# A change to a kernel

A Trainium2 kernel in raw Bass. Each change is traced through the code before it is run; then its result is given, and at the end why.

## The inputs

The reference program's inputs, by name, type and shape:

~~~text
x: float32 [32, 128, 512]
cond_1024: float32 [32, 512]
itok_BxS_2_50255: int32 [32, 128]
L0_cond_router_w: float32 [8, 512]
L0_cond_router_t_w: float32 [8, 512]
L0_cond_router_bias: float32 [8]
L0_cond_sw1: float32 [1024, 512]
L0_cond_sw3: float32 [1024, 512]
L0_cond_sw2: float32 [512, 1024]
L0_cond_rw1: float32 [8, 256, 512]
L0_cond_rw2: float32 [8, 512, 256]
L0_ffn_Wp1: float32 [512, 128]
L0_ffn_bp1: float32 [128]
L0_ffn_Wp2: float32 [128, 8]
L0_ffn_bp2: float32 [8]
L0_ffn_W1: float32 [8, 512, 1024]
L0_ffn_b1: float32 [8, 1024]
L0_ffn_W2: float32 [8, 1024, 512]
L0_ffn_b2: float32 [8, 512]
L0_ffn_Wo: float32 [512, 512]
L0_ffn_bo: float32 [512]
L1_cond_time_maa_k: float32 [512]
L1_cond_time_maa_r: float32 [512]
L1_cond_w_recept: float32 [512, 512]
L1_cond_w_key: float32 [16, 512, 1024]
L1_cond_w_value: float32 [16, 1024, 512]
L1_ffn_wf: float32 [512, 512]
L1_ffn_uf: float32 [512, 512]
L1_ffn_bf: float32 [512]
L1_ffn_wi: float32 [512, 512]
L1_ffn_ui: float32 [512, 512]
L1_ffn_bi: float32 [512]
L1_ffn_wc: float32 [512, 512]
L1_ffn_uc: float32 [512, 512]
L1_ffn_bc: float32 [512]
L1_ffn_wo: float32 [512, 512]
L1_ffn_uo: float32 [512, 512]
L1_ffn_bo: float32 [512]
L1_ffn_in_c: float32 [512]
~~~

## The kernel

This version passes the check below. Parts that the changes do not touch are left out, as marked.

~~~python
import concourse.bass as bass
from concourse import mybir
from contextlib import ExitStack
FP32 = mybir.dt.float32
FP32R = mybir.dt.float32r
BF16 = mybir.dt.bfloat16
I32 = mybir.dt.int32
U32 = mybir.dt.uint32
ALU = mybir.AluOpType
ACT = mybir.ActivationFunctionType
AX = mybir.AxisListType.X
P = 128
NB = 32
NTOK = NB * P
D = 512
DC = D // P
HS = 1024
# ... lines 18 to 20 left out
ER = 8
EH = 16
CAP = NTOK // EH
RT = 2 * NTOK // P + ER
# ... lines 25 to 28 left out
ROUTED_BYTES = ER * 4 * HS * 4
AHEAD_BYTES = 4 * D * 4
UNITS = 6
STATE_BYTES = (2 * D + 2 * UNITS * HS + 2 * D + D) * 4
# ... lines 33 to 39 left out
def wait_for(eng, sem, n):
    if isinstance(n, int) and n <= 0:
        return
    eng.wait_ge(sem, n)
# ... lines 44 to 71 left out
def product(pe, out, a, w, first, last):
    (a_hi, a_lo), (w_hi, w_lo) = a, w
    pe.matmul(out, a_hi, w_hi, start=first, stop=False, skip_group_check=True)
    pe.matmul(out, a_hi, w_lo, start=False, stop=False, skip_group_check=True)
    return pe.matmul(out, a_lo, w_hi, start=False, stop=last, skip_group_check=True)
def sems(nc, ctx, prefix, names):
    own = {n[1:]: nc.alloc_semaphore(prefix + n[1:]) for n in names.split() if n[0] == "~"}
    names = " ".join(n for n in names.split() if n[0] != "~")
    made = {n: ctx.enter_context(nc.semaphore(prefix + n)) for n in names.split()}
    def clear():
        numbers = sorted(sem.num for sem in made.values())
        while numbers:
            run = 1
            while run < len(numbers) and numbers[run] == numbers[0] + run:
                run += 1
            nc.sync.sem_clear(range(numbers[0], numbers[0] + run))
            numbers = numbers[run:]
    ctx.callback(clear)
    return made | own
def stage_shared(nc, ins, d, keep):
    G = 8
    TG = NB // G
    NU = 12
# ... lines 95 to 100 left out
    keep["half"] = nc.alloc_sbuf_tensor_at("s4_half", [P, NW, DC, 2, HS], FP32R, offset=at)
    at = nc.sbuf_top - ROUTED_BYTES - AHEAD_BYTES - CHOICE_BYTES
    for n, name in enumerate(("shared", "bo", "maa_k", "maa_r")):
# ... lines 104 to 109 left out
    keep["w_raw"] = [nc.alloc_sbuf_tensor_at(f"s2_raw{e}", [P, 2, 2, HS], FP32, offset=at + e * 4 * HS * 4) for e in range(ER)]
    keep["x"] = nc.alloc_sbuf_tensor_at("s2_x", [P, 4, D], FP32, offset=at - AHEAD_BYTES)
    with ExitStack() as ctx:
# ... lines 113 to 120 stand in the diff
                 "rank_read members rec_done part_in0 part_in1 part_hi part_lo ~part_out0 ~part_out1")
        keep["early"] = S
        x_grp = right("x_grp", [P, 2, TG, DC, P])
        d_lo = right("d_lo", [P, DC, HS], FP32R)
        d_hi = right("d_hi", [P, DC, HS], FP32R)
        xt_lo = right("xt_lo", [P, TG, DC, P], FP32R)
        xt_hi = right("xt_hi", [P, TG, DC, P], FP32R)
        w_lo = right("w_lo", [P, 2 * DC, HS], FP32R)
        w_hi = right("w_hi", [P, 2 * DC, HS], FP32R)
        sg_h = right("sg_h", [P, 2, 2, TG, P])
# ... lines 131 to 133 left out
        ident = keep["ident"]
# ... lines 135 to 138 left out
        last_col = sb("last_col", [P, P])
        before = sb("before", [P, P], BF16)
# ... lines 141 to 144 left out
        expert_no, new_run, t1, t2 = (pool_b[:, n] for n in range(4))
        part = [x_grp[:, 1].rearrange("p i k n -> p (i k n)").rearrange("p (s n) -> p s n", s=2),
                pool_b[:].rearrange("p a e i -> p (a e i)").rearrange("p (s n) -> p s n", s=2)]
        tile_no = sb("tile_no", [P, RT, ER])
        token_no = sb("token_no", [P, NB], I32)
        ids = sb("ids", [P, NB], I32)
        hash_id = sb("hash_id", [P, NB], I32)
        cond_t = sb("cond_t", [P, DC, NB])
# ... lines 153 to 159 stand in the diff
        member = sb("member", [P, EH, NB], BF16)
        col = sb("col", [P, 8, NB])
        cnt_i = sb("cnt_i", [P, ER], I32)
# ... lines 163 to 167 left out
        NPAIR = 2 * TG
# ... lines 169 to 175 left out
        iota = tri_f
        x_raw = x_grp[:, 0]
        sg, h = sg_h[:, 0], sg_h[:, 1]
# ... lines 179 to 185 stand in the diff
        COLUMNS = ((0, 0), (0, 1), (1, 0), (1, 1))
        NG, NG0 = 3, 2
        gate_ps = [ps(f"gate{n}", [P, TG, P]) for n in range(NG)]
        up_ps = [ps(f"up{n}", [P, TG, P]) for n in range(NG)]
# ... lines 190 to 198 stand in the diff
        tot_ps = ranks_ps[:, 256:512].rearrange("p (e i) -> p e i", e=ER)
        others_ps = up_ps[NG0][:].rearrange("p i n -> p (i n)")[:, 0:256]
        list_ps = aux_ps[:, 0:2 * RT].rearrange("p (v t) -> p v t", v=2)
# ... lines 202 to 204 left out
        POINTS = HC + TG
        part_at = lambda g, point: g * POINTS + point - 9
        is_part = lambda g, point: 0 <= part_at(g, point) < ER * NPART
# ... lines 208 to 231 stand in the diff
            down_units(0)
            for g in range(3, 6):
                score_x(g)
            down_units(1)
            for g in range(6, G):
                score_x(g)
            def raw_part(v):
                e, (name, k) = v // NPART, PARTS[v % NPART]
                sp.dma_start(w_raw[:, v % 2], ins[name][e, :, k]).then_inc(S[f"part_in{v % 2}"], 16)
# ... lines 241 to 247 stand in the diff
                sp.wait_ge(S["part_lo"], v + 1)
                store_part(v)
                if v + 2 < ER * NPART:
                    raw_part(v + 2)
            sp.wait_ge(S["gu"], G * HC)
            for e in range(EARLY):
                sp.dma_start(keep["w_raw"][e][:, :, 1], raw_experts[:, e]).then_inc(S[f"rw_in{e}"], 16)
        @block.gpsimd
# ... lines 256 to 261 stand in the diff
                pool.dma_start(d["hash_in"][i * P:(i + 1) * P], zero[:]).then_inc(S["zero_out"], 16)
            pool.wait_ge(S["rec_done"], 1)
            pool.dma_start(d["rec"].rearrange("i p c -> p i c"), rec[:]).then_inc(S["rec_out"], 16)
            pool.wait_ge(S["h_lo"], G * HC)
# ... lines 266 to 269 left out
                                        ).then_inc(S[f"tile_in{i}"], 16)
        @block.scalar
# ... lines 272 to 291 stand in the diff
                    act.activation(w_hi[:, layer * DC + k:layer * DC + k + 2, half * D:(half + 1) * D],
                                   columns[half][layer][:, k:k + 2], ACT.Copy).then_inc(S["w_hi"], 1)
            def split_down(q):
                for n in range(2):
                    act.wait_ge(S[f"w_in{n}"], q * 16 + 16)
                    act.activation(d_hi[:, q * 2 + n, :], w_raw[:, n, :], ACT.Copy).then_inc(S["w_hi"], 1)
            def part_hi(v):
# ... lines 299 to 302 left out
                act.activation(part[v % 2][:, 0].bitcast(FP32R), w_raw[:, v % 2], ACT.Copy).then_inc(S["part_hi"], 1)
            def chunks(g):
                banks = NG if g else NG0
                for c in range(HC + 1):
                    if g == 0 and c == 6:
                        act.wait_ge(S["logits"], G)
                        act.activation(score, lg_ps, ACT.Sigmoid).then_inc(S["sig"], 1)
                    if c < HC:
# ... lines 311 to 317 stand in the diff
                    if c > 0:
                        act.wait_ge(S["hmul"], g * HC + c)
                        wait_for(act, S["mm2"], g * TG)
                        act.activation(ht_hi[:, c - 1], h[:, (c - 1) % 2], ACT.Copy).then_inc(S["h_hi"], 1)
# ... lines 322 to 325 left out
            def routed_hi(e):
                act.wait_ge(S["gu"], G * HC)
                act.wait_ge(S[f"rw_in{e}"], 16)
                act.activation(keep["w"][:, e, :, 0], keep["w_raw"][e][:, :, 1], ACT.Copy).then_inc(S["rw_hi"], 1)
            def o_out(g):
                for m in range(TG):
                    if g == G - 1:
                        routed_hi(m)
                        if m == TG - 1:
                            routed_hi(EARLY - 1)
                    act.wait_ge(S["mm2"], g * TG + m + 1)
                    wait_for(act, S[f"o_out{m % 2}"], (g * (TG // 2) + m // 2) * 16)
                    if g == 0 and m == 0:
                        act.wait_ge(S["logits"], G)
                    act.activation(o_sb[:, m % 2], o_ps[m % 2][:], ACT.Copy, scale=1.0 / 3.0).then_inc(S["o_ready"], 1)
                    if is_part(g, HC + m):
# ... lines 342 to 349 stand in the diff
                if g + 1 < G:
                    x_hi(g + 1)
                o_out(g)
        @block.vector
        def _(dve):
# ... lines 355 to 359 left out
            def signal(ins_, name):
                ins_.then_inc(S[name], 1)
                dve.wait_ge(S[name], 1)
            def ranks(experts, rank, off, incl, last_step):
                op(dve.tensor_tensor_scan(incl.rearrange("p e i -> p (e i)"),
                                          new_run[:, 0:experts].rearrange("p e i -> p (e i)"),
                                          off.rearrange("p e i -> p (e i)"), 0.0, ALU.mult, ALU.add))
                op(dve.tensor_tensor(off, incl, off, ALU.subtract))
                signal(dve.tensor_tensor(off, off, rank, ALU.add), last_step)
# ... lines 369 to 394 stand in the diff
                                  ALU.subtract).then_inc(S["part_lo"], 1)
            def hash_members():
                dve.wait_ge(S["hash_const"], 16 * n_hash)
                op(dve.tensor_scalar(hid, ids[:], 15, None, ALU.bitwise_and))
# ... lines 399 to 403 left out
                op(dve.tensor_tensor(oh1[:], expert_no, low[:, None, :].to_broadcast([P, EH, NB]), ALU.is_equal))
                signal(dve.tensor_copy(member[:], oh1[:]), "hash_members")
            def hash_totals():
                dve.wait_ge(S["pe_rank"], 1)
                signal(dve.tensor_copy(t1, aux_h), "hash_total_read")
            def hash_slots():
# ... lines 410 to 418 left out
                op(dve.tensor_copy(rec[:, :, SLOTH], slot))
                dve.wait_ge(S["late_const"], 16 * n_late)
# ... lines 421 to 426 stand in the diff
                op(dve.memset(before[:, P - 1:P], 0.0))
                op(dve.tensor_scalar(same_part[:], last_col[:], last, None, ALU.is_equal))
                op(dve.tensor_scalar(other_part[:], last_col[:], last, None, ALU.not_equal))
                op(dve.tensor_scalar(not_last[:], last, -1.0, 1.0, ALU.mult, ALU.add))
            no8 = expert_no[:, 0:ER]
            gate = [col[:, 4], col[:, 5]]
            def choose(c):
                one = (oh1[:, 0:ER], oh2)[c]
                if c == 0:
                    dve.wait_ge(S["sig"], 1)
                    op(dve.tensor_tensor(sel, score, r_bias[:, :, None].to_broadcast([P, ER, NB]), ALU.add))
                best, idx, g = col[:, c], col[:, 2 + c], gate[c]
                op(dve.tensor_reduce(best, sel.rearrange("p e i -> p i e"), AX, ALU.max))
                op(dve.tensor_tensor(t1[:, 0:ER], sel, best[:, None, :].to_broadcast([P, ER, NB]), ALU.is_lt))
# ... lines 441 to 506 left out
            def one_hots(i):
                n = i % TG
                if n == 0:
                    wait_for(dve, S["list_ps"], i // TG)
                for c in range(2):
                    tile, row = place[:, c, 0, i:i + 1], place[:, c, 1, i:i + 1]
                    dve.tensor_scalar(in_tile[:, 2 * n + c], iota[:], row, None, ALU.is_equal).then_inc(S["one_hot"], 1)
                    dve.tensor_scalar(tile_of[:, 2 * n + c, 0], tile_no[:, :, 0], tile, lane[:], ALU.is_equal,
                                      ALU.mult).then_inc(S["one_hot"], 1)
                    dve.tensor_scalar(tile_of[:, 2 * n + c, 1], tile_no[:, :, 0], tile, float(i), ALU.is_equal,
# ... lines 517 to 524 left out
            def hidden(g, c):
                banks = NG if g else NG0
                if c < HC:
# ... lines 528 to 549 stand in the diff
            rank_weights()
# ... lines 551 to 569 stand in the diff
            choose(1)
            hidden(0, 7)
            hidden(0, 8)
            gates()
            slots()
            x_lo(1)
# ... lines 576 to 579 left out
            for g in range(1, G):
                for c in range(HC + 1):
# ... lines 582 to 584 left out
                    if g == 1 and c > TG:
# ... lines 586 to 596 left out
                    elif g > 2:
                        if c == 3:
                            add_list(g - 1)
                        if 3 <= c < 3 + TG:
                            one_hots(g * TG + c - 3)
                if g + 1 < G:
                    x_lo(g + 1)
# ... lines 604 to 606 left out
            add_list(G - 1)
            dve.wait_ge(S["list_sum"], G)
            signal(dve.scalar_tensor_tensor(keep["route"][:, 0], token_list[:, 1], float(P), token_list[:, 0],
                                            ALU.mult, ALU.add), "route")
            for e in range(EARLY):
                dve.wait_ge(S["rw_hi"], e + 1)
                dve.tensor_tensor(keep["w"][:, e, :, 1], keep["w_raw"][e][:, :, 1], keep["w"][:, e, :, 0],
# ... lines 614 to 646 stand in the diff
                            mm = product(pe, out[:], (w_hi[:, u, w], w_lo[:, u, w]),
                                         (xt_hi[:, :, k], xt_lo[:, :, k]), k == 0, k == DC - 1)
                    mm.then_inc(S["gu"], 1)
            def list_tokens(l, g):
                pe.wait_ge(S["one_hot"], (l + 1) * NPAIR * 3)
                pe.wait_ge(S["o_ready"], g * TG)
# ... lines 653 to 657 left out
            def rank():
                pe.wait_ge(S["members"], 1)
                flat8 = member[:, 0:ER].rearrange("p e i -> p (e i)")
                pe.matmul(ranks_ps[:, 0:256], before[:], flat8, start=True, stop=True)
                pe.matmul(ranks_ps[:, 256:512], same_part[:], flat8, start=True, stop=True, skip_group_check=True)
                pe.matmul(others_ps, other_part[:], flat8, start=True, stop=True).then_inc(S["pe_rank"], 1)
# ... lines 664 to 670 stand in the diff
                        if first:
                            rank()
                            pe.wait_ge(S["hash_rank_read"], 1)
                        else:
                            wait_for(pe, S["list_sum"], lists)
                    wait_for(pe, S["o_ready"], g * TG + m - 1)
                    for k in range(HC):
                        if m == 0:
                            pe.wait_ge(S["h_lo"], g * HC + k + 1)
                        mm = product(pe, o_ps[m % 2][:], (ht_hi[:, k, m], ht_lo[:, k, m]), (sw2_hi[:, k], sw2_lo[:, k]),
# ... lines 681 to 708 stand in the diff
            down(1)
            gate_up(2, 0, 1)
            list_tokens(0, 2)
            gate_up(2, 1, 6)
            list_tokens(1, 2)
            gate_up(2, 6, HC)
            down(2, 2)
            with pe.Fori(3, G - 1) as g:
                gate_up(g, 0, 3)
                list_tokens(g - 1, g)
                gate_up(g, 3, HC)
                down(g, g)
            gate_up(G - 1, 0, 3)
            list_tokens(G - 2, G - 1)
            gate_up(G - 1, 3, HC)
            list_tokens(G - 1, G - 1)
            down(G - 1, G)
def stage_routed(nc, ins, d, keep):
    with ExitStack() as ctx:
        sb = lambda n, s, t=FP32: ctx.enter_context(nc.sbuf_tensor("s2_" + n, s, t))
        ps = lambda n, s, t=FP32: ctx.enter_context(nc.psum_tensor("s2_" + n, s, t))
        S = sems(nc, ctx, "s2_", "w_in5 w_in6 w_in7 w_hi w_lo wo_in0 wo_in1 wo_hi wo_lo tx x_hi x_lo mm1 "
# ... lines 731 to 736 left out
        half = keep["half"]
        idx, slots = keep["route"][:, 0], keep["route"][0:1, 1]
        order, table = keep["order"], keep["table"]
        ident = keep["ident"]
        w, w_raw, x = keep["w"], keep["w_raw"], keep["x"]
        ctx.enter_context(nc.sbuf_tensor("s2_loaded_ahead", [P, (ROUTED_BYTES + AHEAD_BYTES) // 4], FP32, side="right"))
        right = lambda n, s, t=FP32: ctx.enter_context(nc.sbuf_tensor("s2_" + n, s, t, side="right"))
        NI = 4
        x_hi = sb("x_hi", [P, 2, DC, P], FP32R)
        x_lo = sb("x_lo", [P, 2, DC, P], FP32R)
# ... lines 747 to 751 left out
        o_sb = right("o_sb", [P, NI, D])
        WO_AT = (5, 9)
        raw_experts = ins["rw"].rearrange("e p (l n) -> p e l n", l=2)
        LATE = [(e, layer) for e in range(EARLY, ER) for layer in range(2)]
# ... lines 756 to 787 left out
        block = ctx.enter_context(nc.Block(no_gpsimd_drain=True))
        @block.sync
        def _(sp):
# ... lines 791 to 795 left out
            for dst, src in ((wp1[:], ins["wp1"]), (wp2[:], ins["wp2"]), (bp1[:], ins["bp1"]),
                             (bp2[:], ins["bp2"].partition_broadcast(NB)), (number[:], ins["c_eight"]),
                             (batch_no[:], ins["c_batch"])):
                sp.dma_start(dst, src).then_inc(S["params_in"], 16)
            def store(i):
                sp.wait_ge(S["o_ready"], i + 1)
                sp.dma_start(d["routed"][i * P:(i + 1) * P], o_sb[:, i % NI]).then_inc(S[f"o_out{i % NI}"], 16)
            def load(i):
# ... lines 804 to 811 left out
                if i == CHECKED[0] - 4:
                    sp.wait_ge(S["ordered"], 1)
                    for dst, src in (("bo", "bo"), ("maa_k", "maa_k"), ("maa_r", "maa_r")):
                        sp.dma_start(keep["s4_" + dst][:], ins[src].partition_broadcast(P)).then_inc(S["s4_params_in"], 16)
# ... lines 816 to 853 left out
        def _(act):
            def x_hi_(i):
                act.wait_ge(S["tx"], i + 1)
                wait_for(act, S["mm1"], i - 1)
                act.activation(x_hi[:, i % 2], tx_ps[i % 2][:], ACT.Copy).then_inc(S["x_hi"], 1)
# ... lines 859 to 862 left out
            def h_hi(i):
                act.wait_ge(S["th"], i + 1)
                wait_for(act, S["mm2"], i - 1)
                act.activation(ht_hi[:, i % 2], th_ps[i % 2], ACT.Copy).then_inc(S["h_hi"], 1)
            def o_copy(i):
                act.wait_ge(S["mm2"], i + 1)
                wait_for(act, S[f"o_out{i % NI}"], i // NI * 16)
                act.activation(o_sb[:, i % NI], o_ps[i % 2][:], ACT.Copy).then_inc(S["o_ready"], 1)
            def late_hi(i):
                n = i - LATE_AT
                if 0 <= n < len(LATE):
                    e, layer = LATE[n]
                    act.wait_ge(S[f"w_in{e}"], 16)
                    act.activation(w[:, e, layer, 0], w_raw[e][:, layer, 1], ACT.Copy).then_inc(S["w_hi"], 1)
            def wo_hi(i):
                if i in WO_AT:
                    m = WO_AT.index(i)
                    act.wait_ge(S[f"wo_in{m}"], 16)
                    act.activation(flat(keep["wo_hi"], m), wo_raw[:], ACT.Copy).then_inc(S["wo_hi"], 1)
            def choose(i):
                if i == 21:
                    act.wait_ge(S["nav"], 1)
                    act.activation(nav[:], nav_ps, ACT.Gelu, bias=bp1[:]).then_inc(S["nav_gelu"], 1)
# ... lines 886 to 890 left out
        def _(dve):
# ... lines 892 to 896 left out
            def signal(ins_, name):
                ins_.then_inc(S[name], 1)
                dve.wait_ge(S[name], 1)
            def x_lo_(i):
                dve.wait_ge(S["x_hi"], i + 1)
                dve.tensor_tensor(x_lo[:, i % 2], tx_ps[i % 2][:], x_hi[:, i % 2], ALU.subtract).then_inc(S["x_lo"], 1)
            def h_lo(i):
                dve.wait_ge(S["h_hi"], i + 1)
                dve.tensor_tensor(ht_lo[:, i % 2], th_ps[i % 2], ht_hi[:, i % 2], ALU.subtract).then_inc(S["h_lo"], 1)
            def late_lo(i):
                n = i - LATE_AT
                if 0 <= n < len(LATE):
                    e, layer = LATE[n]
                    dve.wait_ge(S["w_hi"], n + 1)
                    dve.tensor_tensor(w[:, e, layer, 1], w_raw[e][:, layer, 1], w[:, e, layer, 0],
                                      ALU.subtract).then_inc(S["w_lo"], 1)
            def wo_lo(i):
                if i in WO_AT:
                    m = WO_AT.index(i)
                    dve.wait_ge(S["wo_hi"], m + 1)
                    dve.tensor_tensor(flat(keep["wo_lo"], m), wo_raw[:], flat(keep["wo_hi"], m),
                                      ALU.subtract).then_inc(S["wo_lo"], 1)
# ... lines 919 to 926 left out
            def shift_logits():
                dve.wait_ge(S["logits"], 1)
# ... lines 929 to 1002 left out
        def _(pe):
# ... lines 1004 to 1011 left out
            def turn_x(i):
                pe.wait_ge(E[f"tile_in{i % NI}"], i // NI * 16 + 16)
                wait_for(pe, S["x_lo"], i - 1)
# ... lines 1015 to 1017 left out
            def up(i):
                pe.wait_ge(S["x_lo"], i + 1)
                if EARLY <= i < ER:
                    pe.wait_ge(S["w_lo"], 2 * (i - EARLY) + 1)
# ... lines 1022 to 1035 left out
            def down(i):
                pe.wait_ge(S["h_lo"], i + 1)
                if EARLY <= i < ER:
                    pe.wait_ge(S["w_lo"], 2 * (i - EARLY) + 2)
# ... lines 1040 to 1045 left out
            def choose(i):
# ... lines 1047 to 1051 left out
                if i == 21:
                    pe.wait_ge(S["turned_read"], 1)
                    for k in range(DC):
                        mm = pe.matmul(nav_ps, wp1[:, k], y_t[:, k], start=(k == 0), stop=(k == DC - 1),
                                       skip_group_check=True)
                    mm.then_inc(S["nav"], 1)
                if i == 23:
                    pe.wait_ge(S["nav_gelu"], 1)
                    pe.matmul(logit_ps, nav[:], wp2[:], start=True, stop=True, skip_group_check=True
                              ).then_inc(S["logits"], 1)
                if i == 27:
                    pe.wait_ge(S["key"], 1)
                    pe.transpose(key_ps, c[:, 5:6], ident[0:NB, 0:NB]).then_inc(S["key_turned"], 1)
# ... lines 1065 to 1067 left out
def stage_ffn(nc, ins, d, keep):
    with ExitStack() as ctx:
        sb = lambda n, s, t=FP32: ctx.enter_context(nc.sbuf_tensor("s4_" + n, s, t))
        ps = lambda n, s, t=FP32: ctx.enter_context(nc.psum_tensor("s4_" + n, s, t))
        S = sems(nc, ctx, "s4_", "rec_in1 hrec_in0 hrec_in1 ~routed1_in ~routed2_in b1_in b2_in "
# ... lines 1073 to 1077 left out
        S = S | {n: R["s4_" + n] for n in ("rec_in0", "shared_in", "x_in", "params_in", "w1_in0", "w1_in1", "w2_in00", "w2_in10")}
        keep["ffn"] = S
        ident = keep["ident"]
# ... lines 1081 to 1083 left out
        right = lambda n, s, t=FP32: ctx.enter_context(nc.sbuf_tensor("s4_" + n, s, t, side="right"))
        right("half", [P, HALF_BYTES // 4])
        half = keep["half"]
# ... lines 1087 to 1126 left out
        block = ctx.enter_context(nc.Block(no_gpsimd_drain=True))
# ... lines 1128 to 1136 left out
        def _(sp):
# ... lines 1138 to 1155 left out
            def load_b1(i, n, turn):
                e, new = expert(sp, i), is_new(sp, i)
                wait_apart(sp, S["h_add"], 2 * i)
                sp.dma_start(b1[:], ins["b1"][e].partition_broadcast(P), cond=new).then_inc(S["b1_in"], 16)
            def load_b2(i, n, turn):
                e, new = expert(sp, i), is_new(sp, i)
                wait_apart(sp, S["z_add"], i)
                sp.dma_start(b2[:], ins["b2"][e].partition_broadcast(P), cond=new).then_inc(S["b2_in"], 16)
# ... lines 1164 to 1185 left out
        def _(pool):
# ... lines 1187 to 1204 left out
            def mix(i, n, turn):
                if not (isinstance(i, int) and i == NB - 1):
                    pool.wait_ge(S["prev_in"], i * 48 + 48)
                    pool.tensor_tensor(dx[:], prev[:], x1[:], ALU.subtract).then_inc(S["dx"], 1)
# ... lines 1209 to 1229 left out
        def _(act):
# ... lines 1231 to 1255 left out
            def h_hi(m):
                def stage(i, n, turn):
                    act.wait_ge(S["th"], 2 * i + m + 1)
                    wait_for(act, S["mm2"], i)
                    act.activation(ht_hi[:, m * DC:(m + 1) * DC], th_ps[m][:], ACT.Copy).then_inc(S["h_hi"], 1)
                return stage
            def part_hi(dst, src, turned, used, per, name):
                def stage(i, n, turn):
                    act.wait_ge(S[turned], i + 1)
                    wait_for(act, S[used], per * i)
                    act.activation(dst[:], src[:], ACT.Copy).then_inc(S[name], 1)
                return stage
            def hashed_hi(i, n, turn):
                if isinstance(i, int) and i == NB - 1:
                    act.wait_ge(S["hashed_in"], 16)
                    for c in range(DC):
                        act.activation(keep["w1_hi"][:, c], keep["w1_raw"][:, c], ACT.Copy).then_inc(S["hashed_hi"], 1)
            def copy_r(i, n, turn):
                act.wait_ge(S["mmr"], i + 1)
                wait_for(act, S["r_out"], i * 16)
                act.activation(r[:], r_ps, ACT.Copy).then_inc(S["r_ready"], 1)
# ... lines 1277 to 1281 left out
        def _(dve):
# ... lines 1283 to 1291 left out
            def h_lo(m):
                def stage(i, n, turn):
                    dve.wait_ge(S["h_hi"], 2 * i + m + 1)
                    dve.tensor_tensor(ht_lo[:, m * DC:(m + 1) * DC], th_ps[m][:], ht_hi[:, m * DC:(m + 1) * DC],
                                      ALU.subtract).then_inc(S["h_lo"], 1)
                return stage
            def part_lo(dst, src, hi, hi_done, name):
                def stage(i, n, turn):
                    dve.wait_ge(S[hi_done], i + 1)
                    dve.tensor_tensor(dst[:], src[:], hi[:], ALU.subtract).then_inc(S[name], 1)
# ... lines 1302 to 1325 left out
            def last_mix(i, n, turn):
                if isinstance(i, int) and i == NB - 1:
                    dve.wait_ge(S["prev_in"], NB * 48)
                    dve.wait_ge(S["xk"], NB - 1)
                    dve.tensor_tensor(dx[:], prev[:], x1[:], ALU.subtract).then_inc(S["dx"], 1)
# ... lines 1331 to 1414 left out
def stage_hashed(nc, ins, d, keep):
    with ExitStack() as ctx:
        sb = lambda n, s, t=FP32: ctx.enter_context(nc.sbuf_tensor("s5_" + n, s, t))
        ps = lambda n, s, t=FP32: ctx.enter_context(nc.psum_tensor("s5_" + n, s, t))
        S = sems(nc, ctx, "s5_", "x_in0 x_in1 w1_in w2_in w1_hi w1_lo w2_hi w2_lo tx0 tx1 x_hi0 x_hi1 x_lo0 x_lo1 "
# ... lines 1420 to 1422 left out
        ident = keep["ident"]
# ... lines 1424 to 1432 left out
        right = lambda n, s, t=FP32: ctx.enter_context(nc.sbuf_tensor("s5_" + n, s, t, side="right"))
# ... lines 1434 to 1439 left out
        x_hi = right("x_hi", [P, DC, CAP], FP32R)
# ... lines 1441 to 1443 left out
        x_lo = right("x_lo", [P, DC, CAP], FP32R)
        o_0 = right("o_0", [P, D])
        o_sb = [o_0, o_1]
# ... lines 1447 to 1460 left out
        block = ctx.enter_context(nc.Block(no_gpsimd_drain=True))
        done = {"w1": 1, "w2": 0}
        @block.sync
        def _(sp):
# ... lines 1465 to 1478 left out
            def store(m):
                def stage(e):
                    sp.wait_ge(S[f"o_ready{m}"], e + 1)
                    sp.dma_start(d["hash_out"][bass.ds(e * CAP + m * P, P)], o_sb[m][:]).then_inc(S[f"o_out{m}"], 16)
                return stage
            def load_ahead(e):
                if isinstance(e, int) and e == EH - 1:
# ... lines 1486 to 1490 left out
                    sp.dma_start(first_c[:], ins["in_c"].partition_broadcast(P)).then_inc(S["c_in"], 16)
# ... lines 1492 to 1507 left out
        def _(act):
            def split_w(name, raw, hi, used, per, c0, c1):
                def stage(e):
# ... lines 1511 to 1515 left out
                    for c in range(c0, c1):
                        act.activation(hi[:, c], raw[:, c], ACT.Copy).then_inc(S[name + "_hi"], 1)
                return stage
            def g_hi(e):
                wait_apart(act, S["g_in"], e * 16 + 16)
                act.activation(part(keep["wx_hi"], e), g_raw[:], ACT.Copy).then_inc(S["g_hi"], 1)
            def x_hi_(m):
                def stage(e):
                    act.wait_ge(S[f"tx{m}"], e + 1)
                    wait_for(act, S["h_ps"], NQ * e)
                    act.activation(x_hi[:, :, rows(m)], tx_ps[m][:], ACT.Copy).then_inc(S[f"x_hi{m}"], 1)
# ... lines 1527 to 1533 left out
            def h_hi(q):
                def stage(e):
                    act.wait_ge(S["relu"], NQ * e + q + 1)
                    wait_for(act, S["mm2"], 2 * e)
                    act.activation(quarter(ht_hi, q), quarter(h, q), ACT.Copy).then_inc(S["h_hi"], 1)
                return stage
            def out(m):
                def stage(e):
                    act.wait_ge(S["mm2"], 2 * e + m + 1)
                    wait_for(act, S[f"o_out{m}"], e * 16)
                    act.activation(o_sb[m][:], o_ps[m][:], ACT.Copy).then_inc(S[f"o_ready{m}"], 1)
# ... lines 1545 to 1666 left out
def stage_recurrent(nc, ins, d, keep, out):
    with ExitStack() as ctx:
        sb = lambda n, s, t=FP32: ctx.enter_context(nc.sbuf_tensor("s6_" + n, s, t))
        ps = lambda n, s, t=FP32: ctx.enter_context(nc.psum_tensor("s6_" + n, s, t))
        S = sems(nc, ctx, "s6_", "params_in wo_in wo_hi wo_lo rec_in ~y_in r_in r_sig x2 tx x_raw x_hi x_lo xpart "
                 "gates added acted ig fc c tc c_hi c_lo uo_in ct_ready const_ps const "
                 "p_hi p_lo p_ps p_add p_tanh x1_in0 x1_in1 x1_in2 x1_in3 p_out out0 out1 out2 out3")
        H = keep["hashed"]
        ctx.enter_context(nc.sbuf_tensor("s6_loaded_ahead", [P, STATE_BYTES // 4], FP32, side="right"))
        NG = 3
        G_G, G_I, G_F = range(NG)
        ident = keep["ident"]
# ... lines 1679 to 1685 left out
        bias = sb("bias", [P, NG, D])
# ... lines 1687 to 1689 left out
        x_hi = sb("x_hi", [P, 2, DC, P], FP32R)
        x_lo = sb("x_lo", [P, 2, DC, P], FP32R)
# ... lines 1692 to 1791 left out
                dve.tensor_tensor(x_lo[:, 0], x2t[:, i], x_hi[:, 0], ALU.subtract).then_inc(S["x_lo"], 1)
# ... lines 1793 to 1830 left out
            dve.tensor_tensor(bo[:], g_ps[0][2][:], bo[:], ALU.add).then_inc(S["const"], 1)
# ... lines 1832 to 1921 left out
    "c_tile": ([P, RT, ER], FP32), "c_token": ([P, NB], I32),
# ... lines 1923 to 1934 left out
        "c_tile": np.broadcast_to(np.arange(RT, dtype=np.float32)[None, :, None], (P, RT, ER)),
# ... lines 1936 to 1976 left out
def build(nc, ins, out):
    with ExitStack() as ctx:
# ... lines 1979 to 1983 left out
        keep = {"ident": ctx.enter_context(nc.sbuf_tensor("ident", [P, P], FP32)),
                "route": ctx.enter_context(nc.sbuf_tensor("route", [P, 2, RT], I32)),
                "order": ctx.enter_context(nc.sbuf_tensor("order", [1, 3, NB], I32))}
# ... lines 1987 to 2005 left out
    ins = {n: nc.dram_tensor("in_" + n, shape, dtype, kind="ExternalInput").ap() for n, (shape, dtype) in SHAPES.items()}
# ... lines 2007 to 2009 left out
~~~

## The check

Each version is built for the chip and then run in the instruction-level simulator with its race detector on. The run must end, and the outputs must be finite and agree with the reference within bounds. A version can fail by a data race, a semaphore race, a deadlock, NaN or inf, wrong values, a read of memory that it has not written, or a refusal by the build. The simulator fills memory that was never written with NaN and refuses most reads of bytes that still belong to an earlier tile.

## Change 1, to the kernel above

~~~diff
--- before.py
+++ after.py
@@ -113,8 +113,8 @@
         right = lambda n, s, t=FP32: ctx.enter_context(nc.sbuf_tensor("s1_" + n, s, t, side="right"))
         sb = lambda n, s, t=FP32: ctx.enter_context(nc.sbuf_tensor("s1_" + n, s, t))
         ps = lambda n, s, t=FP32: ctx.enter_context(nc.psum_tensor("s1_" + n, s, t))
-        S = sems(nc, ctx, "s1_", "const hash_const late_const ~x_in0 ~x_in1 logits_t logits_sum logits bias_ps bias "
-                 "half_in00 half_in01 half_in10 half_in11 w_in0 w_in1 "
+        S = sems(nc, ctx, "s1_", "const hash_const late_const ~x_in0 ~x_in1 logits bias_terms first_x0 first_x1 first_x2 first_x3 first_w0 first_w1 first_w2 first_w3 "
+                 "half_in01 half_in10 half_in11 w_in0 w_in1 "
                  "w_hi w_lo ones sig dve pe_rank ~rec_out zeroed ~zero_out ~route ~tile_in0 ~tile_in1 ~tile_in2 ~tile_in3 "
                  "rw_in0 rw_in1 rw_in2 rw_in3 rw_in4 rw_hi "
                  "xt_in xt_hi xt_lo gu silu hmul h_hi h_lo mm2 o_ready ~o_out0 ~o_out1 one_hot list_ps list_sum hash_members hash_total_read hash_rank_read "
@@ -153,7 +153,6 @@
         rt_w = sb("rt_w", [P, DC, ER])
         r_w = sb("r_w", [P, DC, ER])
         r_bias = sb("r_bias", [P, ER])
-        batch_bias = sb("batch_bias", [ER, NB])
         scratch = sb("scratch", [P, 3, ER * NB])
         score, sel, oh2 = (scratch[:, n].rearrange("p (e i) -> p e i", e=ER) for n in range(3))
         oh1 = sb("oh1", [P, EH, NB])
@@ -179,7 +178,8 @@
         ht_hi = sb("ht_hi", [P, HC, TG, P], FP32R)
         ht_lo = sb("ht_lo", [P, HC, TG, P], FP32R)
         o_sb = sb("o_sb", [P, 2, D])
-        logits_sb = o_sb[0:ER].rearrange("e a (i n) -> e a i n", n=P)
+        bias_terms = o_sb[:].rearrange("p a n -> p (a n)").rearrange("p (k e i) -> p k e i", k=DC, e=ER)
+        ones_32 = last_col
         raw_columns = w_raw[:].rearrange("p u (a n) -> p (u a) n", a=2)
         columns = [[raw_columns, x_grp[:, 1].rearrange("p i k n -> p i (k n)")],
                    [sg_h[:].rearrange("p a b i n -> p (a b) (i n)"), raw_columns]]
@@ -190,9 +190,7 @@
         first_ps = ps("first", [P, D])
         aux_ps = ps("aux", [P, D])
         o_ps = [first_ps, aux_ps]
-        score_ps = [gate_ps[NG0], up_ps[NG0]]
         lg_ps = first_ps[:, 0:ER * NB].rearrange("p (e i) -> p e i", e=ER)
-        bias_ps = first_ps[0:ER, 256:256 + NB]
         aux_h = aux_ps[:, :].rearrange("p (e i) -> p e i", e=EH)
         ranks_ps = gate_ps[NG0][:].rearrange("p i n -> p (i n)")
         rank_ps = ranks_ps[:, 0:256].rearrange("p (e i) -> p e i", e=ER)
@@ -208,24 +206,26 @@
         block = ctx.enter_context(nc.Block(no_gpsimd_drain=True))
         @block.sync
         def _(sp):
-            sp.dma_start(x_raw, ins["xt_groups"][0]).then_inc(S["xt_in"], 16)
-            for half, layer in COLUMNS:
+            for k in range(DC):
+                sp.dma_start(x_raw[:, :, k], ins["xt_groups"][0][:, :, k]).then_inc(S[f"first_x{k}"], 16)
+                sp.dma_start(columns[0][0][:, k], ins["sw"][k, :, 0:D]).then_inc(S[f"first_w{k}"], 16)
+            for half, layer in COLUMNS[1:]:
                 units = slice(layer * DC, (layer + 1) * DC)
                 if half and layer:
-                    sp.wait_ge(S["w_lo"], 2)
+                    sp.wait_ge(S["w_lo"], DC)
                 sp.dma_start(columns[half][layer],
                              ins["sw"][units, :, half * D:(half + 1) * D].rearrange("u p n -> p u n")
                              ).then_inc(S[f"half_in{half}{layer}"], 16)
             def score_x(g):
                 if g == 1:
-                    sp.wait_ge(S["w_lo"], 4)
+                    sp.wait_ge(S["w_lo"], DC + 2)
                 if g == 2:
-                    sp.wait_ge(S["xt_lo"], 1)
-                wait_for(sp, S["logits_t"], g - 1)
+                    sp.wait_ge(S["xt_lo"], DC)
+                wait_for(sp, S["logits"], g - 1)
                 sp.dma_start(x_grp[:, g % 2], ins["xt_groups"][g]).then_inc(S[f"x_in{g % 2}"], 16)
             def down_units(q):
                 for n in range(2):
-                    sp.wait_ge(S["w_lo"], 8 + (n + 1 if q else 0))
+                    sp.wait_ge(S["w_lo"], DC + 6 + (n + 1 if q else 0))
                     sp.dma_start(w_raw[:, n], ins["sw"][8 + q * 2 + n]).then_inc(S[f"w_in{n}"], 16)
             score_x(1)
             score_x(2)
@@ -241,7 +241,7 @@
             def store_part(v):
                 e, (name, k) = v // NPART, PARTS[v % NPART]
                 sp.dma_start(d["w"][e * 2 + 2 + (name == "w2"), :, k], part[v % 2]).then_inc(S[f"part_out{v % 2}"], 16)
-            sp.wait_ge(S["w_lo"], NU)
+            sp.wait_ge(S["w_lo"], NU + 2)
             raw_part(0)
             raw_part(1)
             for v in range(ER * NPART):
@@ -256,6 +256,11 @@
         def _(pool):
             pool.memset(zero[:], 0.0).then_inc(S["zeroed"], 1)
             pool.wait_ge(S["zeroed"], 1)
+            for dst, src, name in ((ids[:], ins["ids"], "hash_const"),
+                                   (expert_no, ins["c_expert"], "hash_const"), (new_run, ins["c_run"], "hash_const"),
+                                   (tile_no[:], ins["c_tile"], "late_const"), (token_no[:], ins["c_token"], "late_const"),
+                                   (r_bias[:], ins["r_bias"].partition_broadcast(P), "late_const")):
+                pool.dma_start(dst, src).then_inc(S[name], 16)
             pool.dma_start(d["hash_out"][NTOK:NTOK + 1, :], zero[0:1, :]).then_inc(S["zero_out"], 16)
             for i in range(NB):
                 pool.wait_ge(S["gu"], 3 + i * (HC - 3) // NB)
@@ -272,20 +277,22 @@
         def _(act):
             for dst, src, name in ((rt_w[:], ins["rt_w"], "const"), (cond_t[:], ins["cond_t"], "const"),
                                    (r_w[:], ins["r_w"], "const"), (tri_f[:], ins["c_tri"], "const"),
-                                   (ident[:], ins["c_ident"], "const"), (ids[:], ins["ids"], "hash_const"),
-                                   (expert_no, ins["c_expert"], "hash_const"), (new_run, ins["c_run"], "hash_const"),
-                                   (tile_no[:], ins["c_tile"], "late_const"), (token_no[:], ins["c_token"], "late_const"),
-                                   (r_bias[:], ins["r_bias"].partition_broadcast(P), "late_const")):
+                                   (ident[:], ins["c_ident"], "const")):
                 act.dma_start(dst, src).then_inc(S[name], 16)
             def x_hi(g):
-                act.wait_ge(S["xt_in"], g * 16 + 16)
+                act.wait_ge(S["xt_in"], g * 16)
                 wait_for(act, S["gu"], g * HC)
                 act.activation(xt_hi[:], x_raw, ACT.Copy).then_inc(S["xt_hi"], 1)
             def load_x(g):
-                act.wait_ge(S["xt_lo"], g)
+                act.wait_ge(S["xt_lo"], g + DC - 1)
                 if g == 1:
-                    act.wait_ge(S["logits_t"], G - 1)
+                    act.wait_ge(S["logits"], G - 1)
                 act.dma_start(x_raw, ins["xt_groups"][g]).then_inc(S["xt_in"], 16)
+            def split_first(k):
+                act.wait_ge(S[f"first_x{k}"], 16)
+                act.activation(xt_hi[:, :, k], x_raw[:, :, k], ACT.Copy).then_inc(S["xt_hi"], 1)
+                act.wait_ge(S[f"first_w{k}"], 16)
+                act.activation(w_hi[:, k, 0:D], columns[0][0][:, k], ACT.Copy).then_inc(S["w_hi"], 1)
             def split_columns(half, layer):
                 act.wait_ge(S[f"half_in{half}{layer}"], 16)
                 for k in range(0, DC, 2):
@@ -311,7 +318,7 @@
                         act.wait_ge(S["gu"], g * HC + c + 1)
                         wait_for(act, S["hmul"], g * HC + c - 1)
                         if g == 0 and c == 0:
-                            act.wait_ge(S["w_lo"], 6)
+                            act.wait_ge(S["w_lo"], DC + 4)
                         act.activation(sg[:, c % 2], gate_ps[c % banks][:], ACT.Silu).then_inc(S["silu"], 1)
                     if c == (0 if g else 6) and g + 1 < G:
                         load_x(g + 1)
@@ -342,8 +349,9 @@
                         part_hi(part_at(g, HC + m))
                     act.wait_ge(S["o_ready"], g * TG + m + 1)
                     act.dma_start(d["shared"][g * TG + m], o_sb[:, m % 2]).then_inc(S[f"o_out{m % 2}"], 16)
-            x_hi(0)
-            for half, layer in COLUMNS:
+            for k in range(DC):
+                split_first(k)
+            for half, layer in COLUMNS[1:]:
                 split_columns(half, layer)
             for g in range(G):
                 chunks(g)
@@ -369,26 +377,25 @@
             low = col[:, 0]
             hid = hash_id[:]
             def x_lo(g):
-                dve.wait_ge(S["xt_hi"], g + 1)
+                dve.wait_ge(S["xt_hi"], g + DC)
                 dve.tensor_tensor(xt_lo[:], x_raw, xt_hi[:], ALU.subtract).then_inc(S["xt_lo"], 1)
+            def split_first(k):
+                dve.wait_ge(S["xt_hi"], k + 1)
+                dve.tensor_tensor(xt_lo[:, :, k], x_raw[:, :, k], xt_hi[:, :, k], ALU.subtract).then_inc(S["xt_lo"], 1)
+                dve.wait_ge(S["w_hi"], k + 1)
+                dve.tensor_tensor(w_lo[:, k, 0:D], columns[0][0][:, k], w_hi[:, k, 0:D], ALU.subtract).then_inc(S["w_lo"], 1)
             def split_columns(half, layer):
                 for k in range(0, DC, 2):
                     u, c = slice(layer * DC + k, layer * DC + k + 2), slice(half * D, (half + 1) * D)
-                    dve.wait_ge(S["w_hi"], half * DC + layer * 2 + k // 2 + 1)
+                    dve.wait_ge(S["w_hi"], 2 + half * DC + layer * 2 + k // 2 + 1)
                     dve.tensor_tensor(w_lo[:, u, c], columns[half][layer][:, k:k + 2], w_hi[:, u, c],
                                       ALU.subtract).then_inc(S["w_lo"], 1)
             def split_down(q):
                 for n in range(2):
                     u = 8 + q * 2 + n
-                    dve.wait_ge(S["w_hi"], u + 1)
+                    dve.wait_ge(S["w_hi"], 2 + u + 1)
                     dve.tensor_tensor(d_lo[:, u - 8, :], w_raw[:, n, :], d_hi[:, u - 8, :],
                                       ALU.subtract).then_inc(S["w_lo"], 1)
-            def add_bias(g):
-                dve.wait_ge(S["logits_t"], g + 1)
-                wait_for(dve, S["logits"], g - 1)
-                dve.tensor_tensor(logits_sb[:, g % 2], score_ps[g % 2][0:ER],
-                                  batch_bias[:, g * TG:(g + 1) * TG, None].to_broadcast([ER, TG, P]),
-                                  ALU.add).then_inc(S["logits_sum"], 1)
             def part_lo(v):
                 dve.wait_ge(S["part_hi"], v + 1)
                 dve.tensor_tensor(part[v % 2][:, 1].bitcast(FP32R), w_raw[:, v % 2], part[v % 2][:, 0].bitcast(FP32R),
@@ -421,6 +428,7 @@
                 op(dve.tensor_copy(rec[:, :, TOKEN], token_no[:]))
             def rank_weights():
                 last = ident[:, P - 1:P]
+                dve.wait_ge(S["logits"], 1)
                 op(dve.memset(last_col[:], 0.0))
                 op(dve.memset(last_col[:, P - 1:P], 1.0))
                 op(dve.tensor_copy(before[:], tri_f[:]))
@@ -528,22 +536,22 @@
                     dve.wait_ge(S["silu"], g * HC + c + 1)
                     wait_for(dve, S["h_lo"], g * HC + c - 1)
                     if g == 0 and c == 0:
-                        dve.wait_ge(S["w_lo"], 6)
+                        dve.wait_ge(S["w_lo"], DC + 4)
                     dve.tensor_tensor(h[:, c % 2], sg[:, c % 2], up_ps[c % banks][:], ALU.mult).then_inc(S["hmul"], 1)
                 if c > 0:
                     dve.wait_ge(S["h_hi"], g * HC + c)
                     dve.tensor_tensor(ht_lo[:, c - 1], h[:, (c - 1) % 2], ht_hi[:, c - 1],
                                       ALU.subtract).then_inc(S["h_lo"], 1)
-            x_lo(0)
-            split_columns(0, 0)
+            for k in range(DC):
+                split_first(k)
             split_columns(0, 1)
             dve.wait_ge(S["const"], 16 * n_const)
+            dve.memset(ones_32[:], 1.0).then_inc(S["bias_terms"], 1)
+            dve.tensor_tensor(bias_terms, rt_w[:, :, :, None].to_broadcast([P, DC, ER, NB]),
+                              cond_t[:, :, None, :].to_broadcast([P, DC, ER, NB]), ALU.mult).then_inc(S["bias_terms"], 1)
             dve.memset(ones[:], 1.0).then_inc(S["ones"], 1)
             dve.memset(ones_f[:], 1.0).then_inc(S["ones"], 1)
             dve.tensor_copy(tri[:], tri_f[:]).then_inc(S["ones"], 1)
-            dve.wait_ge(S["bias_ps"], 1)
-            signal(dve.tensor_copy(batch_bias[:], bias_ps), "bias")
-            add_bias(0)
             split_columns(1, 0)
             hash_members()
             split_columns(1, 1)
@@ -551,19 +559,12 @@
             hidden(0, 0)
             hash_totals()
             hidden(0, 1)
-            add_bias(1)
             hidden(0, 2)
-            add_bias(2)
-            add_bias(3)
             hash_slots()
             hidden(0, 3)
             split_down(0)
-            add_bias(4)
-            add_bias(5)
             hidden(0, 4)
             split_down(1)
-            add_bias(6)
-            add_bias(7)
             hidden(0, 5)
             choose(0)
             hidden(0, 6)
@@ -614,33 +615,45 @@
                                   ALU.subtract)
         @block.tensor
         def _(pe):
-            def score_t(g):
-                if g == 0:
-                    pe.wait_ge(S["xt_in"], 16)
-                else:
+            def bias_logits():
+                pe.wait_ge(S["bias_terms"], 2)
+                for k in range(DC):
+                    pe.matmul(lg_ps, ones_32[:], bias_terms[:, k], start=(k == 0), stop=False, skip_group_check=True)
+            def score(g):
+                if g:
                     pe.wait_ge(S[f"x_in{g % 2}"], (g + 1) // 2 * 16)
-                wait_for(pe, S["logits_sum"], g - 1)
-                for k in range(DC):
-                    mm = pe.matmul(score_ps[g % 2][0:ER], r_w[:, k], x_grp[:, g % 2, :, k], start=(k == 0),
-                                   stop=(k == DC - 1))
-                mm.then_inc(S["logits_t"], 1)
-            def turn_scores(g):
-                pe.wait_ge(S["logits_sum"], g + 1)
                 for tt in range(TG):
-                    mm = pe.transpose(lg_ps[:, :, g * TG + tt], logits_sb[:, g % 2, tt], ident[0:ER, 0:ER])
+                    for k in range(DC):
+                        mm = pe.matmul(lg_ps[:, :, g * TG + tt], x_grp[:, g % 2, tt, k], r_w[:, k], start=False,
+                                       stop=(k == DC - 1), skip_group_check=True)
                 mm.then_inc(S["logits"], 1)
+            def first_chunks(last):
+                for layer, outs in enumerate((gate_ps, up_ps)):
+                    if layer:
+                        pe.wait_ge(S["w_lo"], DC + 2)
+                    for c in range(last):
+                        for k in range(DC):
+                            if layer == 0 and c == 0:
+                                pe.wait_ge(S["xt_lo"], k + 1)
+                                pe.wait_ge(S["w_lo"], k + 1)
+                            w = slice(c * P, (c + 1) * P)
+                            u = layer * DC + k
+                            mm = product(pe, outs[c][:], (w_hi[:, u, w], w_lo[:, u, w]),
+                                         (xt_hi[:, :, k], xt_lo[:, :, k]), k == 0, k == DC - 1)
+                        if layer:
+                            mm.then_inc(S["gu"], 1)
             def gate_up(g, first=0, last=HC):
                 static = isinstance(g, int)
                 banks = NG0 if static and g == 0 else NG
                 for c in range(first, last):
                     if c == 0:
-                        pe.wait_ge(S["xt_lo"], g + 1)
+                        pe.wait_ge(S["xt_lo"], g + DC)
                     if static and g == 1 and c == NG0:
                         pe.wait_ge(S["rank_read"], 1)
                     wait_for(pe, S["hmul"], g * HC + (c - banks + 1 if c >= banks else 0))
                     for layer, out in enumerate((gate_ps[c % banks], up_ps[c % banks])):
                         if static and g == 0 and c % DC == 0:
-                            pe.wait_ge(S["w_lo"], c + 2 * layer + 2)
+                            pe.wait_ge(S["w_lo"], c + 2 * layer + DC)
                         for k in range(DC):
                             w = slice(c * P, (c + 1) * P)
                             u = layer * DC + k
@@ -664,7 +677,7 @@
             def down(g, lists=0):
                 first = isinstance(g, int) and g == 0
                 if first:
-                    pe.wait_ge(S["w_lo"], NU)
+                    pe.wait_ge(S["w_lo"], NU + 2)
                     pe.wait_ge(S["sig"], 1)
                 for m in range(TG):
                     if m == 1:
@@ -681,28 +694,21 @@
                                      k == 0, k == HC - 1)
                     mm.then_inc(S["mm2"], 1)
             flat = member[:].rearrange("p e i -> p (e i)")
+            first_chunks(NG0)
             pe.wait_ge(S["const"], 16 * n_const)
-            for k in range(DC):
-                mm = pe.matmul(bias_ps, rt_w[:, k], cond_t[:, k], start=(k == 0), stop=(k == DC - 1))
-            mm.then_inc(S["bias_ps"], 1)
-            score_t(0)
-            gate_up(0, 0, 1)
+            bias_logits()
+            score(0)
             pe.wait_ge(S["ones"], 3)
             pe.wait_ge(S["hash_members"], 1)
             pe.matmul(aux_ps[:, :], ones[:], flat, start=True, stop=True).then_inc(S["pe_rank"], 1)
-            gate_up(0, 1, 2)
-            score_t(1)
-            turn_scores(0)
+            score(1)
             pe.wait_ge(S["hash_total_read"], 1)
             pe.matmul(aux_ps[:, :], tri[:], flat, start=True, stop=True).then_inc(S["pe_rank"], 1)
             for c in range(2, 5):
                 gate_up(0, c, c + 1)
-                score_t(2 * c - 2)
-                turn_scores(2 * c - 3)
-                score_t(2 * c - 1)
-                turn_scores(2 * c - 2)
+                score(2 * c - 2)
+                score(2 * c - 1)
             gate_up(0, 5, 6)
-            turn_scores(G - 1)
             gate_up(0, 6, HC)
             down(0)
             gate_up(1)
~~~

### Trace

1. The diff in order.
   - Semaphores: `logits_t logits_sum bias_ps bias half_in00` go; `bias_terms`, `first_x0..3` and `first_w0..3` come (net +4).
   - `batch_bias` goes. `logits_sb` becomes `bias_terms`, a view of `o_sb`; `ones_32` aliases `last_col`. `score_ps` and `bias_ps` go.
   - SP: the first x group and `columns[0][0]` load in four pieces; `w_lo`, `xt_lo` and `logits` thresholds move.
   - Pool: takes six constant DMAs from ACT.
   - ACT: `split_first`, and new `xt_in`, `xt_lo`, `w_lo` and `logits` waits.
   - DVE: `split_first`, new thresholds, `add_bias` gone, two bias writes, and a `logits` wait in `rank_weights`.
   - PE: `bias_logits`, `score` straight into `lg_ps`, `first_chunks`, a new order.

2. `w_hi` and `w_lo` counts. ACT increments `w_hi` 4 times in `split_first`, then 2 for each of (0,1), (1,0), (1,1), then 4 in the down units: 4, 6, 8, 10, 14. DVE waits `2 + half*DC + layer*2 + k//2 + 1`: (0,1) gives 5, 6; (1,0) gives 7, 8; (1,1) gives 9, 10. `split_down` waits `2 + u + 1`: 11 to 14. Each names its own producer. `w_lo` climbs alike, and `NU + 2` = 14 is its total.

3. Does any reload overtake a reader? `columns[1][1]` goes into `w_raw` after `w_lo >= 4`, and all four pieces of `columns[0][0]` have then been read by DVE, and by ACT before it through `w_hi`. `score_x(1)` overwrites `x_grp[:, 1]` after `DC + 2` = 6, when (0,1) is split. `sg`/`h` overwrite `columns[1][0]` after `DC + 4` = 8, exactly after (1,0). `down_units(0)` waits 10, after (1,1); `down_units(1)` waits 11 and 12, after each half of the first down load is consumed. All are sufficient.

4. `xt_*` counts. Group 0 gives `xt_hi` and `xt_lo` 4 each. For g=1, `x_hi` waits `xt_in >= 16`, the first `load_x`; `x_lo` waits `xt_hi >= 5`; `gate_up(1)` waits `xt_lo >= 5`. For g=7 the figures are 112, 11 and 11. `load_x(g)` waits `g + 3`: 4 for g=1, 10 for g=7, so the previous group's split is complete. For g=1 it also waits `logits >= 7`, so `score(6)`, last reader of `x_grp[:, 0]`, is done.

5. Score loads. `score_x(g)` waits `logits >= g-1`, hence `score(g-2)` on the same half. g=2: logits 1, after `score(0)`; g=7: logits 6, after `score(5)`. PE waits `(g+1)//2*16` on `x_in{g%2}`: g=1 16, g=2 16, g=3 32, g=7 64. Only one load per parity is in flight, so no completion can stand in for another. `score(0)` has no direct DMA wait; does anything order it? `first_chunks` waited `xt_lo >= 4`, whose DVE increments follow `xt_hi`, which ACT gives after all four `first_x` waits. Ordered.

6. `first_chunks(2)`. For the gate, c=0, k=0..3 waits `xt_lo` and `w_lo` at k+1; c=1 reuses the same pieces. Up waits `w_lo >= 6`, which covers units 4..7 in columns 0:512; c=0, 1 touch columns 0:256. The four outputs are four separate full banks (TG*P = 512 fp32). `gu` reaches 1 and 2 after the up products, and PE completes matmuls in order, so the gate banks are complete too. `gate_up(0,2,3)` waits `hmul >= 1` before reusing bank 0. At c=4 the thresholds are 8 and 10, matching (1,0) and (1,1).

7. The bias sum. `bias_terms` has 4*8*32 = 1024 elements, `o_sb` 2*512. Three free dimensions fit the 3-D patterns that the Trainium skill (DVE scalar operands) gives for tensor-tensor. Both inputs come under `const >= 16*n_const`, with the five const DMAs still on ACT. `ones_32` is filled whole before the matmul. Its product sums rt_w*cond_t over partitions and k, giving every token row the bias for (e, i). `lg_ps[:, :, g*TG+tt]` then gets x^T r_w, shape [128, 8], step 32.

8. Do the accumulation bits hold? `bias_logits` k=0 has `start=True` over 256 columns, all 128 partitions. It clears bank `first_ps` and sets those columns' bits. The Trainium skill on PSUM states that a later matmul without the first flag adds where the bit is set. No later `start=True` hits that bank before the sigmoid: aux matmuls use `aux_ps`, gates use others, and `down(0)` waits `sig`. The sum stands. Columns 256..511 are not read through `lg_ps`.

9. Aliases. `rank_weights` rewrites `last_col` after `logits >= 1`; that increment is on the last matmul of `score(0)`, issued after `bias_logits`, so PE's reads of `ones_32` are over. `o_sb` is first rewritten at g=0, m=0 after `logits >= 8`, covering reads of `bias_terms`. `ranks_ps` in `gate_ps[2]` and `others_ps` in `up_ps[2]` lose their former scoring users, so nothing needs fencing there against those users.

10. Could the new order lock?
    - PE reaches `bias_logits` after `w_lo` 6, and DVE writes the terms right after split (0,1), before any PE-dependent wait.
    - DVE's new wait for logits 1 needs only that and `const`.
    - SP's `score_x(2)` needs logits 1, then `down_units(0)` needs 10.
    - `score(2..5)` need loads placed before `down_units(1)`. That needs DVE `split_down(0)` after `hidden(0,3)`, which needs gu 4 from `gate_up(0,3)`, issued before `score(4)`.
    - `score(6)` and `score(7)` then get their loads; `gate_up(0,4)` needs hmul 3 and `w_lo` 8 and 10.
    - ACT waits for logits 8 at c=6, and `gate_up(0,5)` wants hmul 4. ACT's `split_down` call lines are left out, as are most of those in `part_hi`; nothing printed closes a cycle.

11. Pool constants. Plain DMAs are legal on Pool, and counts stay three `hash_const` and three `late_const`. Pool waits only for its own memset first. `hash_members` and `hash_slots` wait for them; `choose(0)` follows `hash_slots`, which covers `r_bias`. The later zero stores that wait for `gu` come after these DMAs.

12. Remaining places. In the PE block `score` is a local function; the tensor `score` is used by ACT and DVE in their own scopes, so the shadowing is harmless. The piecewise x views interleave 128-element runs without overlap, and each has its own semaphore. Part buffers over `x_grp[:, 1]` are first written at g=0, point 9, after ACT's wait for logits 8. Bias now enters the fp32 sum first; rounding shifts slightly, and only a near-tie in the top choice could notice.

13. No fault is found. The riskiest access is the overwrite of `last_col`, closed by `dve.wait_ge(S["logits"], 1)`; next are the unstarted `score` accumulations, closed by `start=(k == 0)` in `bias_logits`. Residual risk lies in unprinted lines and rounding. The forecast is a pass.

Verdict before the run: it passes the check (chance of passing: 86 in 100).

### Result

The version deadlocked.

~~~text
DeadlockException: Deadlock detected!
simulate(): machine quiescent with 17 timeline(s) still parked — deadlock:
  core 0 I-10930: parked on SemWait { wait: SyncWait { sync_type: semaphore, id: 107, ant_name: Some("s1_tile_in2"), wait_mode: sem_ge_imm, wait_value: Some(192), wait_reg: None }, receive_overhead_ns: 12 }
  core 0 I-4271: parked on SemWait { wait: SyncWait { sync_type: semaphore, id: 198, ant_name: Some("s2_o_ready"), wait_mode: sem_ge_imm, wait_value: Some(45), wait_reg: None }, receive_overhead_ns: 0 }
  core 0 I-5055: parked on Pool's wait for descriptor-ring space: semaphore 114 is at 0 and must reach 48, the software DGE's count for a DMA issued earlier. If it was cleared without a dma_reset, or decremented other than by inc_swdge_sem(mode="sub"), Pool hangs here on hardware too.
  core 0 I-5712: parked on SemWait { wait: SyncWait { sync_type: semaphore, id: 189, ant_name: Some("s2_tx"), wait_mode: sem_ge_imm, wait_value: Some(47), wait_reg: None }, receive_overhead_ns: 4 }
  core 0 I-6324: parked on SemWait { wait: SyncWait { sync_type: semaphore, id: 190, ant_name: Some("s2_x_hi"), wait_mode: sem_ge_imm, wait_value: Some(47), wait_reg: None }, receive_overhead_ns: 7 }
[cut]
~~~

## Trying a fix

The printed part of the cut message has Pool waiting for descriptor-ring space: semaphore 114 is 0 and must reach 48. Three DMAs at 16 make 48. Change 1 moved three `hash_const` and three `late_const` loads to `pool.dma_start`, but both names lack `~`. `sems` therefore registers them for `clear`, whose `nc.sync.sem_clear` zeroes them when stage 1 ends. Counted in `sems` order from `s1_tile_in2` at 107, `hash_const` is likely 114. Pool later needs that old count to reuse the ring and waits forever; the `s2_` waits likely follow. The printed Pool completions `rec_out`, `zero_out` and `tile_in` carry `~`. Both constant semaphores must keep their counts. Marking both does so and leaves the loads on Pool; marking only `hash_const` would leave the same slip in `late_const`.

~~~diff
--- before.py
+++ after.py
@@ -114,5 +114,5 @@
         sb = lambda n, s, t=FP32: ctx.enter_context(nc.sbuf_tensor("s1_" + n, s, t))
         ps = lambda n, s, t=FP32: ctx.enter_context(nc.psum_tensor("s1_" + n, s, t))
-        S = sems(nc, ctx, "s1_", "const hash_const late_const ~x_in0 ~x_in1 logits bias_terms first_x0 first_x1 first_x2 first_x3 first_w0 first_w1 first_w2 first_w3 "
+        S = sems(nc, ctx, "s1_", "const ~hash_const ~late_const ~x_in0 ~x_in1 logits bias_terms first_x0 first_x1 first_x2 first_x3 first_w0 first_w1 first_w2 first_w3 "
                  "half_in01 half_in10 half_in11 w_in0 w_in1 "
                  "w_hi w_lo ones sig dve pe_rank ~rec_out zeroed ~zero_out ~route ~tile_in0 ~tile_in1 ~tile_in2 ~tile_in3 "
~~~

Both semaphores stay outside `made`, so `clear` skips them and each keeps its 48 for Pool's later ring checks. Lookups through `made | own` and all thresholds stay the same. The cost is two semaphores held for the rest of the kernel, which could exhaust the 256 on the core, of which some are reserved, if a later stage sits at the limit. The deadlock may also have hidden a wrong value or a race in the reordered first stage. Both risks look modest. Chance of passing: 87 in 100.

The patched version passed the check.

The run confirms that keeping both counts past the stage's end cures the fault (the patched version was not run on a chip). It does not show which of the two semaphores is 114, nor test either mark alone. The later Pool DMA that waits for the ring space stands in lines left out, so its place is inferred from the message. The patch adds no wait and keeps all six loads on Pool; it gives up two semaphore numbers that would otherwise be freed at the end of stage 1. The printed lines show no further place to mend.

## Why change 1 failed

The deciding rule comes from the message: Pool's software DGE checks, before it reuses ring space, the completion count of a DMA issued earlier, so that count may not be cleared without a `dma_reset` while Pool still has that check to make. Before the change `act.dma_start` issued the six loads, outside the software DGE, so the stage-end clear did no harm. By the message, Pool hangs on hardware too.

The trace in hindsight. Step 11 stopped short: "Plain DMAs are legal on Pool, and counts stay three `hash_const` and three `late_const`." That sentence is true, but the step checked issue and count but not the semaphore's life after the wait, and so took a semaphore good for an ACT DMA to be equally good for a Pool DMA. The contrast was visible before the run: in the printed list `~zero_out`, `~rec_out` and `~tile_in0` to `~tile_in3` carry the mark, and the two moved names do not.

Step 1 noted the move to Pool but passed over the missing mark. Step 10 looked for a cycle only among stage-one waits, whereas the hang shows in Pool's later work. Step 13 wrongly forecast a pass and placed the residual risk "in unprinted lines and rounding", although the lines that decide, the semaphore list, `clear` and the moved DMAs, are all printed.

To carry over. When a DMA moves to the Pool queue, check whether its completion semaphore is cleared without a `dma_reset`, or decremented other than by `inc_swdge_sem(mode="sub")`, while Pool still issues DMAs later, and compare its declaration with those of the other Pool DMAs' semaphores.
